# A change to a kernel

A Trainium2 kernel in Tile. Each change is traced through the code before it is run; then its result is given, and at the end why.

## The inputs

From the reference program:

~~~python
kernel_name = 'mk_adaln_ffn_d2_seqx_r2_0e5e32'
~~~

The reference program's inputs, by name, type and shape:

~~~text
x: float32 [32, 128, 1024]
itok_B_1_198: int32 [32]
itok_B_0_6: int32 [32]
L0_cond_weights: float32 [200, 128, 128]
L0_ffn_gate_w: float32 [64, 1024]
L0_ffn_wg: float32 [64, 1024, 384]
L0_ffn_wu: float32 [64, 1024, 384]
L0_ffn_wd: float32 [64, 384, 1024]
L1_cond_W: float32 [1024, 1024]
L1_cond_A: float32 [8, 16, 1024]
L1_cond_Bm: float32 [8, 1024, 16]
L1_cond_scalings: float32 [8]
L1_ffn_base_w: float32 [1024, 1024]
L1_ffn_base_b: float32 [1024]
L1_ffn_router_w: float32 [8, 1024]
L1_ffn_router_b: float32 [8]
L1_ffn_lora_A: float32 [8, 1024, 16]
L1_ffn_lora_B: float32 [8, 16, 1024]
~~~

## The kernel

This version passes the check below.

~~~python
from contextlib import ExitStack
import concourse.bass as bass
import concourse.tile as tile
from concourse import mybir
from concourse.masks import make_identity
from concourse._compat import with_exitstack
F32 = mybir.dt.float32
I32 = mybir.dt.int32
U32 = mybir.dt.uint32
AF = mybir.ActivationFunctionType
ALU = mybir.AluOpType
AX = mybir.AxisListType
PSUM = bass.MemoryType.PSUM
DRAM = bass.MemoryType.DRAM
P = 128
NB = 32
NT = NB * P
H = 1024
HC = H // P
E = 64
K = 8
I = 384
IC = I // P
CAP = 256
NJ = CAP // P
LOW = -3.0e38
LORA_SCALING = 2.0
E2 = 8
R = 16
GB = 4
NX = E2 * R + E2
NO = H + NX
BLOCKS = [(0, 388), (388, 776), (776, NO)]
PIECES = [(0, 126), (126, 320), (320, 512)]
BW = 388
NS = BLOCKS[1][1]
NA = NX + R
HH = HC // 2
KC = HC + 2
NQP = NB // 2
Q = 32
NQ = P // Q
W4 = H // NQ
@with_exitstack
def kernel_body(
    ctx: ExitStack,
    tc: tile.TileContext,
    x: bass.AP,
    cond: bass.AP,
    adapter: bass.AP,
    cond_w: bass.AP,
    x_q: bass.AP,
    gate_w: bass.AP,
    wg: bass.AP,
    wu: bass.AP,
    wd: bass.AP,
    WB: bass.AP,
    AT: bass.AP,
    scal: bass.AP,
    head_w: bass.AP,
    base_b: bass.AP,
    router_b: bass.AP,
    lora_B: bass.AP,
    out: bass.AP,
):
    nc = tc.nc
    dram = ctx.enter_context(tc.tile_pool(name="dram", bufs=1, space=DRAM))
    const = ctx.enter_context(tc.tile_pool(name="const", bufs=1))
    comb = ctx.enter_context(tc.tile_pool(name="comb", bufs=1))
    hbuf = dram.tile([NT + P, H], F32, name="hbuf")
    ybuf = dram.tile([NT + P, H], F32, name="ybuf")
    ranks = dram.tile([E, NB + 1, 2, P], F32, name="ranks")
    cwbuf = dram.tile([P, HC, NS], F32, name="cwbuf")
    ident = const.tile([P, P], F32, name="ident")
    make_identity(nc, ident)
    ones = const.tile([P, P], F32, name="ones")
    nc.gpsimd.memset(ones, 1.0)
    pcol = const.tile([P, 1], F32, name="pcol")
    nc.gpsimd.iota(
        pcol, pattern=[[0, 1]], base=0, channel_multiplier=1, allow_small_or_imprecise_dtypes=True
    )
    iota_t = const.tile([P, P], F32, name="iota_t")
    nc.gpsimd.iota(
        iota_t, pattern=[[1, P]], base=0, channel_multiplier=0, allow_small_or_imprecise_dtypes=True
    )
    row0 = const.tile([P, E], F32, name="row0")
    nc.gpsimd.iota(
        row0,
        pattern=[[NB + 1, E]],
        base=0,
        channel_multiplier=0,
        allow_small_or_imprecise_dtypes=True,
    )
    slotc = const.tile([P, NJ], F32, name="slotc")
    nc.gpsimd.iota(
        slotc,
        pattern=[[P, NJ]],
        base=0,
        channel_multiplier=1,
        allow_small_or_imprecise_dtypes=True,
    )
    quad = const.tile([P, 1], F32, name="quad")
    over = const.tile([P, NQ - 1], F32, name="over")
    for q in range(1, NQ):
        nc.vector.tensor_scalar(over[:, q - 1 : q], pcol, float(q * Q), None, ALU.is_ge)
    nc.vector.tensor_reduce(quad, over, AX.X, ALU.add)
    inquad = const.tile([P, 1], F32, name="inquad")
    nc.vector.tensor_scalar(inquad, quad, -float(Q), pcol, ALU.mult, ALU.add)
    mytok = const.tile([P, 1], F32, name="mytok")
    nc.vector.tensor_scalar(mytok, inquad, float(NQ), quad, ALU.mult, ALU.add)
    upon = const.tile([P, P], F32, name="upon")
    nc.vector.tensor_scalar(upon, iota_t, mytok, None, ALU.is_ge)
    order = const.tile([P, P], F32, name="order")
    nc.vector.tensor_scalar(order, iota_t, mytok, None, ALU.is_equal)
    qrow = const.tile([P, 1], F32, name="qrow")
    nc.vector.tensor_scalar(qrow, quad, float(P), None, ALU.mult)
    qmask = const.tile([P, NQ], F32, name="qmask")
    nc.vector.tensor_scalar(qmask, iota_t[:, 0:NQ], quad, None, ALU.is_equal)
    spread = const.tile([P, P], F32, name="spread")
    nc.gpsimd.iota(
        spread,
        pattern=[[0, NQ], [1, Q]],
        base=0,
        channel_multiplier=0,
        allow_small_or_imprecise_dtypes=True,
    )
    nc.vector.tensor_scalar(spread, spread, inquad, None, ALU.is_equal)
    cond_i = const.tile([P, NB], I32, name="cond_i")
    nc.sync.dma_start(cond_i, cond.to_broadcast([P, NB]))
    cond_rows = const.tile([P, NB], I32, name="cond_rows")
    nc.vector.tensor_scalar(cond_rows, cond_i, float(P), pcol, ALU.mult, ALU.add)
    adapter_i = const.tile([P, NB], I32, name="adapter_i")
    scal_bc = const.tile([P, E2], F32, name="scal_bc")
    adapter_rows = const.tile([P, NB], I32, name="adapter_rows")
    adapter_f = const.tile([P, NB], F32, name="adapter_f")
    smask = const.tile([P, NB, E2], F32, name="smask")
    own = const.tile([P, HC], F32, name="own")
    far = const.tile([P, 1], F32, name="far")
    rb_bc = const.tile([P, E2], F32, name="rb_bc")
    G_sb = comb.tile([P, NO], F32, name="G_sb")
    wpool = ctx.enter_context(ExitStack())
    wts = wpool.enter_context(tc.tile_pool(name="wts", bufs=2, side="right"))
    fpool = ctx.enter_context(ExitStack())
    fs = fpool.enter_context(tc.tile_pool(name="fs", bufs=1))
    pf = fpool.enter_context(tc.tile_pool(name="pf", bufs=1, space=PSUM))
    slot_tok = fs.tile([P, E * NJ], I32, name="slot_tok")
    slot_w = fs.tile([P, E * NJ], F32, name="slot_w")
    slot_row = fs.tile([P, E * NJ * NQ], I32, name="slot_row")
    upto = fs.tile([P, E, NB], F32, name="upto")
    def head_block(n):
        lo, hi = BLOCKS[n]
        hw = wts.tile([P, HC * BW], F32, name=f"hw_{n}", tag="wg")
        hw = hw[:, 0 : HC * (hi - lo)].rearrange("p (j o) -> p j o", j=HC)
        sync.dma_start(hw, head_w[:, lo:hi].rearrange("(j p) o -> p j o", p=P))
        return hw
    def left_block(u, k, tag):
        wb = wts.tile([P, 3, HC, P], F32, name=f"WB_{u}_{k}", tag=tag)
        sync.dma_start(wb, WB[:, 3 * k : 3 * k + 3, :, :])
        return [wb[:, d, :, :] for d in range(3)]
    def multiplied(n, d, hw, left, pool, tag, pe):
        w = BLOCKS[n][1] - BLOCKS[n][0]
        pcw = pool.tile([P, 512], F32, name=f"pcw_{n}_{d}", tag=tag)[:, 0:w]
        for j in range(HC):
            if j == HC // 2:
                yield
            pe.matmul(pcw, left[d][:, j, :], hw[:, j, :], start=(j == 0), stop=(j == HC - 1))
        yield pcw
    def kept(ins):
        tc.keep_in_program_order(ins)
        return ins
    class InOrder:
        def __init__(self, engine):
            self.engine = engine
        def __getattr__(self, name):
            op = getattr(self.engine, name)
            return lambda *args, **kw: kept(op(*args, **kw))
    dve, pe, act, pool, sync = (
        InOrder(e) for e in (nc.vector, nc.tensor, nc.scalar, nc.gpsimd, nc.sync)
    )
    def looked_up(es):
        n = len(es)
        u = es[0]
        some = upto[:, u : u + n, :]
        batch = fs.tile([P, n, NJ], F32, name=f"batch_{u}", tag="batch", bufs=3)
        rank = fs.tile([P, n, NJ], F32, name=f"rank_{u}", tag="rank", bufs=3)
        for j in range(NJ):
            past = fs.tile([P, n, NB], F32, name=f"past_{u}_{j}", tag="past")
            dve.tensor_scalar(past, some, slotc[:, j : j + 1], None, ALU.is_le)
            dve.tensor_reduce(batch[:, :, j], past, AX.X, ALU.add)
            dve.tensor_tensor(past, past, some, ALU.mult)
            dve.tensor_reduce(rank[:, :, j], past, AX.X, ALU.max)
            dve.tensor_scalar(
                rank[:, :, j], rank[:, :, j], -1.0, slotc[:, j : j + 1], ALU.mult, ALU.add
            )
        row = fs.tile([P, n, NJ], I32, name=f"row_{u}", tag="row", bufs=3)
        dve.tensor_tensor(
            row, batch, row0[:, u : u + n].unsqueeze(2).to_broadcast([P, n, NJ]), ALU.add
        )
        return {"u": u, "n": n, "batch": batch, "rank": rank, "row": row, "rk": None, "got": 0}
    def fetched(some, count):
        if some["rk"] is None:
            some["rk"] = fs.tile(
                [P, some["n"] * NJ, 2, P], F32, name=f"rkg_{some['u']}", tag="rkg"
            )
        for s in range(some["got"], some["got"] + count):
            kept(
                nc.gpsimd.indirect_dma_start(
                    out=some["rk"][:, s, :, :].rearrange("p i t -> p (i t)"),
                    out_offset=None,
                    in_=ranks.rearrange("e b i t -> (e b) (i t)"),
                    in_offset=bass.IndirectOffsetOnAxis(
                        ap=some["row"][:, s // NJ, s % NJ : s % NJ + 1], axis=0
                    ),
                )
            )
        some["got"] += count
    def found(some, lo, hi):
        u = some["u"] + lo
        n = (hi - lo) * NJ
        flat = some["batch"][:, lo:hi, :].rearrange("p e j -> p (e j)")
        rank = some["rank"][:, lo:hi, :].rearrange("p e j -> p (e j)")
        rk = some["rk"][:, lo * NJ : hi * NJ, :, :]
        hit = fs.tile([P, n, P], F32, name=f"hit_{u}", tag="hit")
        place = fs.tile([P, n], F32, name=f"place_{u}", tag="place")
        dve.tensor_tensor(
            hit, rk[:, :, 0, :], rank.unsqueeze(2).to_broadcast([P, n, P]), ALU.is_le
        )
        dve.tensor_reduce(place, hit, AX.X, ALU.add)
        yield
        dve.tensor_tensor(
            hit,
            iota_t.unsqueeze(1).to_broadcast([P, n, P]),
            place.unsqueeze(2).to_broadcast([P, n, P]),
            ALU.is_equal,
        )
        dve.tensor_tensor(hit, hit, rk[:, :, 1, :], ALU.mult)
        yield
        mine = slice(u * NJ, u * NJ + n)
        dve.tensor_reduce(slot_w[:, mine], hit, AX.X, ALU.add)
        empty = fs.tile([P, n], F32, name=f"empty_{u}", tag="empty")
        dve.tensor_scalar(empty, flat, float(NB), pcol, ALU.is_equal, ALU.mult)
        dve.tensor_tensor(place, place, empty, ALU.add)
        tok = fs.tile([P, n], F32, name=f"tok_{u}", tag="tok")
        dve.scalar_tensor_tensor(tok, flat, float(P), place, ALU.mult, ALU.add)
        quarter = fs.tile([P, n], F32, name=f"quarter_{u}", tag="quarter")
        dve.scalar_tensor_tensor(quarter, flat, float(NQ * P), place, ALU.mult, ALU.add)
        byq = fs.tile([P, n, NQ], F32, name=f"byq_{u}", tag="byq")
        dve.tensor_tensor(
            byq,
            quarter.unsqueeze(2).to_broadcast([P, n, NQ]),
            qmask.unsqueeze(1).to_broadcast([P, n, NQ]),
            ALU.mult,
        )
        dve.tensor_copy(slot_tok[:, mine], tok)
        some["byq"] = (u, n, byq)
    def rows_spread(some):
        u, n, byq = some["byq"]
        prow = pf.tile([P, 512], F32, name=f"prow_{u}", tag="prow")[:, 0 : n * NQ]
        pe.matmul(
            prow, spread, byq.rearrange("p s q -> p (s q)"), start=True, stop=True
        )
        some["prow"] = (slice(u * NJ * NQ, (u * NJ + n) * NQ), prow)
    def found_at_once(some, lo, hi):
        for _ in found(some, lo, hi):
            pass
    def placed(some):
        rows, prow = some["prow"]
        dve.tensor_scalar(slot_row[:, rows], prow, qrow, None, ALU.add)
    quarters = hbuf.rearrange("n (a w) -> (n a) w", a=NQ)
    def gathered(e):
        halves = []
        for j in range(NJ):
            xin = fs.tile([P, NQ, W4], F32, name=f"xin_{e}_{j}", tag="xin", bufs=4)
            for q in range(NQ):
                s = (e * NJ + j) * NQ + q
                kept(
                    nc.gpsimd.indirect_dma_start(
                        out=xin[:, q, :],
                        out_offset=None,
                        in_=quarters,
                        in_offset=bass.IndirectOffsetOnAxis(
                            ap=slot_row[:, s : s + 1], axis=0
                        ),
                    )
                )
            halves.append(xin)
        return halves
    ppool = ExitStack()
    pa_big = ppool.enter_context(tc.tile_pool(name="pa_big", bufs=4, space=PSUM))
    pa_sm = ppool.enter_context(tc.tile_pool(name="pa_sm", bufs=3, space=PSUM))
    with (
        tc.tile_pool(name="a1", bufs=1) as a1,
        tc.tile_pool(name="a6", bufs=6) as a6,
        tc.tile_pool(name="a2", bufs=2) as a2,
    ):
        xs, ws, hTs, hqs, plogs, tops, lefts_of, exs, masks, wts_of = ({} for _ in range(10))
        def loaded_batch(b):
            ws[b] = a6.tile([P, P], F32, name=f"w_{b}", tag="w_b")
            pool.indirect_dma_start(
                out=ws[b],
                out_offset=None,
                in_=cond_w,
                in_offset=bass.IndirectOffsetOnAxis(ap=cond_rows[:, b : b + 1], axis=0),
            )
            xs[b] = a6.tile([P, HC, P], F32, name=f"x_{b}", tag="x_q")
            queue = pool if 2 <= b < 6 else sync
            queue.dma_start(xs[b].rearrange("p j c -> p (j c)"), x_q[b])
        def carried(b):
            sync.dma_start(ybuf[b * P : (b + 1) * P, :], x[b])
        def mixed(b):
            hT = a2.tile([P, HC, P], F32, name=f"hT_{b}", tag="hT", bufs=4)
            x_b, w_b = xs.pop(b), ws.pop(b)
            for n in range(2):
                ph = pa_big.tile([P, HH, P], F32, name=f"ph_{b}_{n}", tag="big")
                for j in range(HH):
                    pe.matmul(ph[:, j, :], x_b[:, n * HH + j, :], w_b, start=True, stop=True)
                act.copy(hT[:, n * HH : (n + 1) * HH, :], ph)
            hTs[b] = hT
        def as_rows(b):
            hqs[b] = a2.tile([P, NQ, HC, Q], F32, name=f"hq_{b}", tag="hq", bufs=3)
            dve.transpose(
                hqs[b].rearrange("p b j c -> p j b c"),
                hTs[b].rearrange("p j (b i) -> p j b i", i=Q),
            )
        def stored(b):
            act.dma_start(
                hbuf[b * P : (b + 1) * P, :], hqs.pop(b).rearrange("p b j c -> p (b j c)")
            )
        def logits(b):
            g, t = divmod(b, GB)
            if t == 0:
                plogs[g] = pa_sm.tile([P, GB, E], F32, name=f"plog_{g}", tag="sm")
            hT = hTs[b]
            for j in range(HC):
                pe.matmul(
                    plogs[g][:, t, :],
                    hT[:, j, :],
                    gw_sb[:, j, :],
                    start=(j == 0),
                    stop=(j == HC - 1),
                )
        def topped(b):
            g, t = divmod(b, GB)
            if t == 0:
                tops[g] = a2.tile([P, GB, K], F32, name=f"top_{g}", tag="top")
                lefts_of[g] = a2.tile([P, GB, E], F32, name=f"left_{g}", tag="left")
            dve.max(tops[g][:, t, :], plogs[g][:, t, :])
            dve.match_replace(lefts_of[g][:, t, :], tops[g][:, t, :], plogs[g][:, t, :], LOW)
            if t == GB - 1:
                nmax = a2.tile([P, GB], F32, name=f"nmax_{g}", tag="nmax")
                dve.tensor_scalar(nmax, tops[g][:, :, 0], -1.0, None, ALU.mult)
                masks[g] = a2.tile([P, GB, E], F32, name=f"mask_{g}", tag="mask")
                dve.tensor_scalar(masks[g], lefts_of[g], LOW, None, ALU.is_equal)
                exs[g] = nmax
        def powers(g):
            nmax = exs[g]
            exs[g] = a2.tile([P, GB, E], F32, name=f"ex_{g}", tag="ex")
            for t in range(GB):
                act.activation(
                    exs[g][:, t, :], plogs[g][:, t, :], AF.Exp, bias=nmax[:, t : t + 1]
                )
        def weights_of(g):
            wt = a2.tile([P, GB, E], F32, name=f"wt_{g}", tag="wt")
            dve.tensor_tensor(wt, exs[g], masks[g], ALU.mult)
            wsum = a2.tile([P, GB], F32, name=f"wsum_{g}", tag="wsum")
            dve.tensor_reduce(wsum, wt, AX.X, ALU.add)
            rsum = a2.tile([P, GB], F32, name=f"rsum_{g}", tag="rsum")
            dve.reciprocal(rsum, wsum)
            dve.tensor_tensor(wt, wt, rsum.unsqueeze(2).to_broadcast([P, GB, E]), ALU.mult)
            wts_of[g] = wt
        def counted(g):
            mask, wt = masks[g], wts_of[g]
            pcnt = pf.tile([P, 512], F32, name=f"pcnt_{g}", tag="prow")
            pcnt = pcnt[:, 0 : GB * E].rearrange("p (t e) -> p t e", t=GB)
            pe.matmul(pcnt, ones, mask, start=True, stop=True)
            for t in range(GB):
                b = g * GB + t
                if b == 0:
                    dve.tensor_copy(upto[:, :, b], pcnt[:, t, :])
                else:
                    dve.tensor_tensor(upto[:, :, b], upto[:, :, b - 1], pcnt[:, t, :], ALU.add)
            for i in range(2):
                rk_sb = a2.tile([E, 2, 2, P], F32, name=f"rk_{g}_{i}", tag="rk")
                prk = pa_sm.tile([E, 2, 2, P], F32, name=f"prk_{g}_{i}", tag="sm")
                for t in range(2):
                    pe.matmul(prk[:, t, 0, :], mask[:, 2 * i + t, :], upon, start=True, stop=True)
                    pe.matmul(prk[:, t, 1, :], wt[:, 2 * i + t, :], order, start=True, stop=True)
                act.copy(rk_sb, prk)
                two = slice(g * GB + 2 * i, g * GB + 2 * i + 2)
                act.dma_start(ranks[:, two, :, :], rk_sb)
        def combined(n, d):
            lo, hi = BLOCKS[n]
            halves = multiplied(n, d, hws[n], lefts, pa_big, "big", pe)
            next(halves)
            yield
            pcw = next(halves)
            if d < HC:
                cw = fs.tile([P, BW], F32, name=f"cw_{n}_{d}", tag="cw", bufs=3)[:, 0 : hi - lo]
                act.copy(cw, pcw)
                act.dma_start(cwbuf[:, d, lo:hi], cw)
            else:
                act.copy(G_sb[:, lo:hi], pcw)
            yield
        loaded_batch(0)
        gw_sb = a1.tile([P, HC, E], F32, name="gw_sb")
        sync.dma_start(gw_sb.rearrange("p j e -> p (j e)"), gate_w)
        for b in range(1, 6):
            loaded_batch(b)
        zeros = a1.tile([P, 256], F32, name="zeros")
        dve.memset(zeros, 0.0)
        pad = a1.tile([E, 2, P], F32, name="pad")
        dve.memset(pad[:, 0, :], float(NT))
        dve.memset(pad[:, 1, :], 0.0)
        rest = [(0, d) for d in range(HC + 1)]
        copies = iter(range(NB))
        def some_rows():
            for _ in combined(*rest.pop(0)):
                pass
        for b in range(NB):
            mixed(b)
            if b >= 1:
                as_rows(b - 1)
                stored(b - 1)
            if b >= 2:
                logits(b - 2)
            if b >= 3:
                topped(b - 3)
            g, t = divmod(b - 7, GB)
            if t == 0 and g >= 0:
                powers(g)
                weights_of(g)
            elif t == 1 and g >= 0:
                counted(g)
            if b + 6 < NB:
                loaded_batch(b + 6)
            if b == 2:
                hws = {0: head_block(0)}
                lefts = left_block("a", 0, "wd")
            if b == 5:
                lefts += left_block("a", 1, "wd")
            if b == 9:
                lefts += left_block("a", 2, "wu")
            if b == 22:
                hws[1] = head_block(1)
            if b >= 10:
                carried(next(copies))
            if b in (8, 11, 14, 17, 20, 23, 26):
                some_rows()
            if b == 25:
                for buf in (hbuf, ybuf):
                    pool.dma_start(
                        buf[NT : NT + P, :].rearrange("p (n c) -> p n c", c=256),
                        zeros.unsqueeze(1).to_broadcast([P, H // 256, 256]),
                    )
                pool.dma_start(ranks[:, NB, :, :], pad)
        logits(NB - 2)
        counted(NB // GB - 2)
        as_rows(NB - 1)
        stored(NB - 1)
        topped(NB - 3)
        topped(NB - 2)
        some_rows()
        logits(NB - 1)
        topped(NB - 1)
        powers(NB // GB - 1)
        weights_of(NB // GB - 1)
        some_rows()
        counted(NB // GB - 1)
    part = {0: looked_up([0, 1, 2, 3])}
    fetched(part[0], 2 * NJ)
    nc.sync.dma_start(adapter_i, adapter.to_broadcast([P, NB]))
    nc.sync.dma_start(scal_bc, scal.to_broadcast([P, E2]))
    nc.sync.dma_start(rb_bc, router_b.to_broadcast([P, E2]))
    def batch_needs():
        dve.tensor_scalar(adapter_rows, adapter_i, float(P), pcol, ALU.mult, ALU.add)
        dve.tensor_copy(adapter_f, adapter_i)
        dve.tensor_tensor(
            smask,
            adapter_f.unsqueeze(2).to_broadcast([P, NB, E2]),
            iota_t[:, 0:E2].unsqueeze(1).to_broadcast([P, NB, E2]),
            ALU.is_equal,
        )
        dve.tensor_tensor(
            smask, smask, scal_bc.unsqueeze(1).to_broadcast([P, NB, E2]), ALU.mult
        )
        dve.tensor_scalar(own, iota_t[:, 0:HC], float(Q), inquad, ALU.mult, ALU.add)
        dve.tensor_scalar(far, quad, float(W4), None, ALU.mult)
        dve.tensor_scalar(own, own, far, None, ALU.add)
    with (
        tc.tile_pool(name="b1", bufs=1, reuse_waits="tile") as b1,
        tc.tile_pool(name="b2", bufs=2, reuse_waits="tile") as b2,
        ExitStack() as bpool,
    ):
        def columns(e, halves):
            xT = b2.tile([P, HC, CAP], F32, name=f"xT_{e}", tag="xT")
            for j in range(NJ):
                dve.transpose(
                    xT[:, :, j * P : (j + 1) * P].rearrange("p j (q r) -> p q j r", r=Q),
                    halves[j].rearrange("p q (j c) -> p q j c", c=Q),
                )
            return xT
        def loaded(e):
            wg_sb = wts.tile([P, HC * BW], F32, name=f"wg_{e}", tag="wg")
            queue = sync if e == 0 else nc.sync
            queue.dma_start(wg_sb[:, 0 : HC * I], wg[e])
            wg_sb = wg_sb[:, 0 : HC * I].rearrange("p (j i) -> p j i", j=HC)
            wu_sb = wts.tile([P, HC, I], F32, name=f"wu_{e}", tag="wu")
            queue.dma_start(wu_sb.rearrange("p j i -> p (j i)"), wu[e])
            if e == 0:
                for b in copies:
                    carried(b)
            wd_sb = wts.tile([P, IC, H], F32, name=f"wd_{e}", tag="wd")
            queue.dma_start(wd_sb.rearrange("p i h -> p (i h)"), wd[e])
            return wg_sb, wu_sb, wd_sb
        def weight_sums(e, wg_sb, wu_sb, right):
            b11, b21 = wg_sb[:, 0:HH, :], wg_sb[:, HH:HC, :]
            b12, b22 = wu_sb[:, 0:HH, :], wu_sb[:, HH:HC, :]
            t1, t2, t4 = (
                b1.tile([P, HH, I], F32, name=f"t{k}_{e}", tag=f"t{k}") for k in (1, 2, 4)
            )
            right.update({1: b11, 2: b21, 3: b22, 4: t4, 5: t1, 6: t2, 7: b12})
            yield dve.tensor_tensor(t1, b12, b11, ALU.subtract)
            yield dve.tensor_tensor(b12, b22, b12, ALU.subtract)
            yield dve.tensor_tensor(t2, b22, t1, ALU.subtract)
            yield dve.tensor_tensor(t4, b21, t2, ALU.subtract)
        def token_sums(e, xT, left):
            a11, a12 = xT[:, 0:HH, 0:P], xT[:, HH:HC, 0:P]
            a21, a22 = xT[:, 0:HH, P:CAP], xT[:, HH:HC, P:CAP]
            s1, s2, s4 = (
                b1.tile([P, HH, P], F32, name=f"s{k}_{e}", tag=f"s{k}") for k in (1, 2, 4)
            )
            left.update({1: a11, 2: a12, 3: s4, 4: a22, 5: s1, 6: s2, 7: a21})
            yield dve.tensor_tensor(s1, a21, a22, ALU.add)
            yield dve.tensor_tensor(a21, a11, a21, ALU.subtract)
            yield dve.tensor_tensor(s2, s1, a11, ALU.subtract)
            yield dve.tensor_tensor(s4, a12, s2, ALU.subtract)
        def product(into, k, left, right, js=range(HH), start=False, stop=False):
            for j in js:
                pe.matmul(
                    into,
                    left[k][:, j, :],
                    right[k][:, j, :],
                    start=(start and j == 0),
                    stop=(stop and j == HH - 1),
                    skip_group_check=True,
                )
        def bank(e, tag, width, bufs=1):
            return pb.tile([P, 512], F32, name=f"p{tag}_{e}", tag=tag, bufs=bufs)[:, 0:width]
        def kept_copy(e, name, src, width=I):
            out = b1.tile([P, width], F32, name=f"{name}_{e}", tag=name)
            act.copy(out, src)
            return out
        def sigmoid(e, name, gate):
            h = b1.tile([P, I], F32, name=f"{name}_{e}", tag=name)
            act.activation(h, gate, AF.Sigmoid)
            return h
        def added(one, other):
            dve.tensor_tensor(one, one, other, ALU.add)
            return one
        def weighed(e, j, h, up):
            s = e * NJ + j
            dve.scalar_tensor_tensor(h, h, slot_w[:, s : s + 1], up, ALU.mult, ALU.mult)
        def gated(e, x, p1, left, right, tokens, weights, downs):
            v = bank(e, "v", I)
            product(v, 5, left, right, start=True)
            p5 = kept_copy(e, "p5", v)
            late = e == 0
            for _ in range(0 if late else 2):
                next(weights, None)
            for _ in downs:
                pass
            product(x, 6, left, right)
            u2 = kept_copy(e, "u2", x)
            y = bank(e, "y", I)
            product(y, 2, left, right, start=True, stop=True)
            gate1 = added(p1, y)
            product(x, 7, left, right)
            u3 = kept_copy(e, "u3", x)
            h1 = sigmoid(e, "h1", gate1)
            next(tokens, None)
            if e == 0:
                rows_spread(part[0])
                placed(part[0])
            dve.tensor_tensor(h1, h1, gate1, ALU.mult)
            up2 = added(u3, p5)
            product(v, 3, left, right, stop=True)
            up1 = added(u2, v)
            weighed(e, 0, h1, up1)
            searched(e)
            product(x, 4, left, right, stop=True)
            h2 = sigmoid(e, "h2", x)
            gate2 = kept_copy(e, "gate2", x)
            dve.tensor_tensor(h2, h2, gate2, ALU.mult)
            weighed(e, 1, h2, up2)
            next(tokens, None)
            next(tokens, None)
            for _ in range(3 if late else 0 if e in find or e in look else 1):
                next(weights, None)
            return h1, h2
        def turned(e, j, h):
            pt = pb.tile([P, 4, P], F32, name=f"pth_{e}_{j}", tag="pth")
            for i in range(IC):
                pe.transpose(pt[:, i, :], h[:, i * P : (i + 1) * P], ident)
            hT = b1.tile([P, IC + j, P], F32, name=f"hT{j}_{e}", tag=f"hT{j}")
            act.copy(hT[:, 0:IC, :], pt[:, 0:IC, :])
            return hT
        def down_sums(e, wd_sb, right):
            b11, b12 = wd_sb[:, 0, 0:512], wd_sb[:, 0, 512:H]
            b21, b22 = wd_sb[:, 1, 0:512], wd_sb[:, 1, 512:H]
            t1, t2, t4 = (
                b1.tile([P, 512], F32, name=f"td{k}_{e}", tag=f"td{k}") for k in (1, 2, 4)
            )
            right.update({1: b11, 2: b21, 3: b22, 4: t4, 5: t1, 6: t2, 7: b12})
            yield dve.tensor_tensor(t1, b12, b11, ALU.subtract)
            yield dve.tensor_tensor(t2, b22, t1, ALU.subtract)
            yield dve.tensor_tensor(b12, b22, b12, ALU.subtract)
            yield dve.tensor_tensor(t4, b21, t2, ALU.subtract)
        def down(e, h, wd_sb, right, following, tokens, weights):
            def term(into, left, cols, start=False, stop=False):
                pe.matmul(into, left, cols, start=start, stop=stop, skip_group_check=True)
            third = [wd_sb[:, 2, 0:512], wd_sb[:, 2, 512:H]]
            hT0 = turned(e, 0, h[0])
            x1 = q1 = None
            if following is not None:
                x1 = bank(e + 1, "x", I, bufs=3)
                product(x1, 1, *following, range(0, HH // 2), start=True)
            x = bank(f"{e}d", "x", 512, bufs=3)
            term(x, hT0[:, 0, :], right[1], start=True)
            p1 = kept_copy(e, "p1d", x, 512)
            if following is not None:
                product(x1, 1, *following, range(HH // 2, HH))
            if e in place:
                rows_spread(part[place[e]])
            hT1 = turned(e, 1, h[1])
            if following is not None:
                q1 = kept_copy(e + 1, "p1", x1)
            s1, s2, s4 = (
                b1.tile([P, P], F32, name=f"sd{k}_{e}", tag=f"sd{k}") for k in (1, 2, 4)
            )
            dve.tensor_tensor(s1, hT1[:, 0, :], hT1[:, 1, :], ALU.add)
            dve.tensor_tensor(s2, s1, hT0[:, 0, :], ALU.subtract)
            dve.tensor_tensor(
                hT1[:, 0:4:3, :], hT0[:, 0:3:2, :], hT1[:, 0:3:2, :], ALU.subtract
            )
            dve.tensor_tensor(s4, hT0[:, 1, :], s2, ALU.subtract)
            if e in place:
                placed(part[place[e]])
            next(tokens, None)
            for _ in weights:
                pass
            o = [b2.tile([P, H], F32, name=f"o_{e}_{j}", tag=f"o{j}", bufs=1) for j in range(NJ)]
            y = bank(f"{e}d", "y", 512)
            term(y, hT0[:, 1, :], right[2], start=True)
            v = bank(f"{e}d", "v", 512)
            term(v, hT1[:, 2, :], third[1], start=True)
            term(x, s2, right[6])
            u2 = kept_copy(e, "u2d", x, 512)
            term(v, s1, right[5])
            p5 = kept_copy(e, "p5d", v, 512)
            term(y, hT0[:, 2, :], third[0], stop=True)
            term(x, hT1[:, 0, :], right[7])
            u3 = kept_copy(e, "u3d", x, 512)
            dve.tensor_tensor(o[0][:, 0:512], p1, y, ALU.add)
            term(v, s4, right[3])
            term(v, hT1[:, 3, :], third[1], stop=True)
            dve.tensor_tensor(o[1][:, 512:H], u3, p5, ALU.add)
            term(x, hT1[:, 1, :], right[4])
            term(x, hT1[:, 2, :], third[0], stop=True)
            dve.tensor_tensor(o[0][:, 512:H], u2, v, ALU.add)
            act.copy(o[1][:, 0:512], x)
            return x1, q1, o
        fetch, find, place, look = {}, {}, {}, {}
        for k in range(1, E // 4):
            for e, count in ((4 * k - 8, 4), (4 * k - 7, 4)):
                if k > 1:
                    fetch.setdefault(e, []).append((k, count))
            for e in (4 * k - 5, 4 * k - 4, 4 * k - 3):
                find.setdefault(max(e, 0), []).append(k)
            place[4 * k - 3] = k
            if k > 1:
                look[max(4 * k - 10, 0)] = k
        search = {}
        def searched(e):
            for k in find.get(e, ()):
                if k not in search:
                    search[k] = found(part[k], 0, 4)
                next(search[k], None)
            if e in look:
                part[look[e]] = looked_up(list(range(4 * look[e], 4 * look[e] + 4)))
        mine = loaded(0)
        left, right = {}, {}
        for d in range(HC + 1):
            step = combined(1, d)
            next(step)
            if d == 1:
                batch_needs()
            elif d == 2:
                found_at_once(part[0], 0, 1)
                rows_spread(part[0])
                placed(part[0])
                xin = gathered(0)
            elif d == 3:
                fetched(part[0], 2 * NJ)
                found_at_once(part[0], 1, 2)
                rows_spread(part[0])
                for _ in weight_sums(0, *mine[:2], right):
                    pass
                placed(part[0])
                halves = gathered(1)
                xT = columns(0, xin)
                for _ in token_sums(0, xT, left):
                    pass
            next(step)
        ppool.close()
        pb = bpool.enter_context(tc.tile_pool(name="pb", bufs=1, space=PSUM, reuse_waits="tile"))
        x1 = bank(0, "x", I, bufs=3)
        product(x1, 1, left, right, start=True)
        p1 = kept_copy(0, "p1", x1)
        found_at_once(part[0], 2, 4)
        part[1] = looked_up([4, 5, 6, 7])
        fetched(part[1], 4 * NJ)
        for e in range(E):
            wd_sb = mine[2]
            following = ({}, {})
            tokens = weights = iter(())
            if e + 1 < E:
                mine = loaded(e + 1)
                xT = columns(e + 1, halves)
                tokens = token_sums(e + 1, xT, following[0])
                weights = weight_sums(e + 1, *mine[:2], following[1])
            if 0 < e < E - 2:
                halves = gathered(e + 2)
            downs = {}
            h = gated(e, x1, p1, left, right, tokens, weights, down_sums(e, wd_sb, downs))
            if e == 0:
                halves = gathered(e + 2)
            left, right = following
            x1, p1, o = down(e, h, wd_sb, downs, following if e + 1 < E else None, tokens, weights)
            for j in range(NJ):
                s = e * NJ + j
                kept(
                    nc.gpsimd.indirect_dma_start(
                        out=ybuf,
                        out_offset=bass.IndirectOffsetOnAxis(ap=slot_tok[:, s : s + 1], axis=0),
                        in_=o[j],
                        in_offset=None,
                        compute_op=ALU.add,
                    )
                )
                if j == 0:
                    for k, count in fetch.get(e, ()):
                        fetched(part[k], count)
    fpool.close()
    c1 = ctx.enter_context(tc.tile_pool(name="c1", bufs=1, reuse_waits="tile"))
    c2 = ctx.enter_context(tc.tile_pool(name="c2", bufs=2, reuse_waits="tile"))
    pc_p = ctx.enter_context(tc.tile_pool(name="pc_p", bufs=4, space=PSUM, reuse_waits="tile"))
    pc_x = ctx.enter_context(tc.tile_pool(name="pc_x", bufs=1, space=PSUM, reuse_waits="tile"))
    pc_t = ctx.enter_context(tc.tile_pool(name="pc_t", bufs=2, space=PSUM, reuse_waits="tile"))
    X0 = c1.tile([P, KC, 2 * P], F32, name="X_0", tag="X")
    chan = c1.tile([P, 2, 512], F32, name="chan")
    BM = c1.tile([P, KC, 2, 512], F32, name="BM")
    pxw = [c1.tile([P, HC, NA], F32, name=f"pxw_{i}") for i in range(2)]
    step = c1.tile([P, HC], F32, name="step")
    dve.tensor_scalar(step, iota_t[:, 0:HC], float(P), None, ALU.mult)
    dve.tensor_tensor(
        chan.rearrange("p n (k c) -> p (n k) c", c=P),
        iota_t.unsqueeze(1).to_broadcast([P, HC, P]),
        step.unsqueeze(2).to_broadcast([P, HC, P]),
        ALU.add,
    )
    t1, t2, t4 = (c1.tile([P, KC // 2, 512], F32, name=f"ts{k}") for k in (1, 2, 4))
    def rows_of(k):
        return BM.rearrange("p (c k) n w -> p k c n w", k=2)[:, k]
    def map_sums(lo, hi):
        b11, b12 = rows_of(0)[:, :, 0, lo:hi], rows_of(0)[:, :, 1, lo:hi]
        b21, b22 = rows_of(1)[:, :, 0, lo:hi], rows_of(1)[:, :, 1, lo:hi]
        yield dve.tensor_tensor(t1[:, :, lo:hi], b12, b11, ALU.subtract)
        dve.tensor_tensor(t2[:, :, lo:hi], b22, t1[:, :, lo:hi], ALU.subtract)
        dve.tensor_tensor(b12, b22, b12, ALU.subtract)
        yield dve.tensor_tensor(t4[:, :, lo:hi], b21, t2[:, :, lo:hi], ALU.subtract)
    right = {
        1: rows_of(0)[:, :, 0, :],
        2: rows_of(1)[:, :, 0, :],
        3: rows_of(1)[:, :, 1, :],
        4: t4,
        5: t1,
        6: t2,
        7: rows_of(0)[:, :, 1, :],
    }
    def with_ones(d, lo, hi, src):
        dve.scalar_tensor_tensor(
            BM[:, d, :, lo:hi], chan[:, :, lo:hi], own[:, d : d + 1], src, ALU.is_equal, ALU.add
        )
    def loaded_x1(q, side):
        rows = ybuf[q * 2 * P : (q + 1) * 2 * P, :]
        xq = side.tile([P, 2 * NQ, W4], F32, name=f"xq_{q}", tag="xq", bufs=1)
        for a in range(NQ):
            nc.sync.dma_start(
                xq[a * Q : (a + 1) * Q, :, :],
                rows[:, a * W4 : (a + 1) * W4].rearrange("(q r) w -> r q w", r=Q),
            )
        return xq
    def own_maps(q):
        ab = c2.tile([P, 2, HC * R], F32, name=f"ab_{q}", tag="ab")
        for t in range(2):
            b = 2 * q + t
            pool.indirect_dma_start(
                out=ab[:, t, :],
                out_offset=None,
                in_=AT,
                in_offset=bass.IndirectOffsetOnAxis(ap=adapter_rows[:, b : b + 1], axis=0),
            )
        return ab
    def turned_x1(q, xq, side):
        X = X0 if q == 0 else side.tile([P, KC, 2 * P], F32, name=f"X_{q}", tag="X", bufs=1)
        for t in range(2):
            dve.transpose(
                X[:, 0:HC, t * P : (t + 1) * P].rearrange("p j (q r) -> p q j r", r=Q),
                xq[:, t * NQ : (t + 1) * NQ, :].rearrange("p q (j c) -> p q j c", c=Q),
            )
        return X
    def inner(q, X, ab):
        px = pc_x.tile([P, 2, NA], F32, name=f"px_{q}", tag="px")
        for t in range(2):
            act.copy(
                pxw[t][:, :, NX:NA], ab[:, t, :].rearrange("p (j r) -> p j r", j=HC)
            )
            for j in range(HC):
                pe.matmul(
                    px[:, t, :],
                    X[:, j, t * P : (t + 1) * P],
                    pxw[t][:, j, :],
                    start=(j == 0),
                    stop=(j == HC - 1),
                )
        pxs = c2.tile([P, 2, NX], F32, name=f"pxs_{q}", tag="pxs")
        act.copy(pxs, px[:, :, 0:NX])
        xm = c2.tile([P, 2, E2, R], F32, name=f"xm_{q}", tag="xm")
        dve.tensor_tensor(
            xm,
            px[:, :, NX:NA].unsqueeze(2).to_broadcast([P, 2, E2, R]),
            smask[:, 2 * q : 2 * q + 2, :].unsqueeze(3).to_broadcast([P, 2, E2, R]),
            ALU.mult,
        )
        return pxs, xm
    def turned_in(q, X, chunk, m):
        pt = pc_t.tile([P, 2, P], F32, name=f"pt_{q}_{chunk}", tag="pt")
        for t in range(2):
            pe.transpose(pt[:, t, :], m[:, t].rearrange("p e r -> p (e r)"), ident)
        act.copy(X[:, chunk, :], pt.rearrange("p t c -> p (t c)"))
    def corrected(q, X, pxs):
        pg = pc_x.tile([P, 2, NX], F32, name=f"pg_{q}", tag="pg")
        for t in range(2):
            pe.matmul(
                pg[:, t, :],
                X[:, HC + 1, t * P : (t + 1) * P],
                G_sb[:, 0:NX],
                start=True,
                stop=True,
            )
        return pg
    def routed(q, pxs, pg):
        dve.tensor_tensor(pxs, pxs, pg, ALU.add)
        lg = c2.tile([P, 2, E2], F32, name=f"lg_{q}", tag="lg")
        dve.tensor_tensor(
            lg, pxs[:, :, E2 * R : NX], rb_bc.unsqueeze(1).to_broadcast([P, 2, E2]), ALU.add
        )
        nmax = c2.tile([P, 2], F32, name=f"nmaxc_{q}", tag="nmaxc")
        dve.tensor_reduce(nmax, lg, AX.X, ALU.max, negate=True)
        ex = c2.tile([P, 2, E2], F32, name=f"exc_{q}", tag="exc")
        top = c2.tile([P, 2, 8], F32, name=f"topc_{q}", tag="topc")
        idx = c2.tile([P, 2, 8], U32, name=f"idxc_{q}", tag="idxc")
        for t in range(2):
            act.activation(ex[:, t, :], lg[:, t, :], AF.Exp, bias=nmax[:, t : t + 1])
        for t in range(2):
            dve.max(top[:, t, :], ex[:, t, :])
            dve.max_index(idx[:, t, :], top[:, t, :], ex[:, t, :])
        idxf = c2.tile([P, 2, 2], F32, name=f"idxfc_{q}", tag="idxfc")
        dve.tensor_copy(idxf, idx[:, :, 0:2])
        tsum = c2.tile([P, 2], F32, name=f"tsumc_{q}", tag="tsumc")
        dve.tensor_reduce(tsum, top[:, :, 0:2], AX.X, ALU.add)
        rtop = c2.tile([P, 2], F32, name=f"rtopc_{q}", tag="rtopc")
        dve.reciprocal(rtop, tsum)
        gv = c2.tile([P, 2, 2], F32, name=f"gv_{q}", tag="gv")
        dve.scalar_tensor_tensor(
            gv,
            top[:, :, 0:2],
            LORA_SCALING,
            rtop.unsqueeze(2).to_broadcast([P, 2, 2]),
            ALU.mult,
            ALU.mult,
        )
        pick = c2.tile([P, 2, 2, E2], F32, name=f"pick_{q}", tag="pick")
        for t in range(2):
            dve.tensor_tensor(
                pick[:, t],
                iota_t[:, 0:E2].unsqueeze(1).to_broadcast([P, 2, E2]),
                idxf[:, t, :].unsqueeze(2).to_broadcast([P, 2, E2]),
                ALU.is_equal,
            )
        dve.tensor_tensor(
            pick, pick, gv.unsqueeze(3).to_broadcast([P, 2, 2, E2]), ALU.mult
        )
        gate = c2.tile([P, 2, E2], F32, name=f"gate_{q}", tag="gate")
        dve.tensor_tensor(gate, pick[:, :, 0, :], pick[:, :, 1, :], ALU.add)
        mid = c2.tile([P, 2, E2, R], F32, name=f"mid_{q}", tag="mid")
        dve.tensor_tensor(
            mid,
            pxs[:, :, 0 : E2 * R].rearrange("p t (e r) -> p t e r", e=E2),
            gate.unsqueeze(3).to_broadcast([P, 2, E2, R]),
            ALU.mult,
        )
        return mid
    def token_sums2(q, X):
        A = X.rearrange("p (c k) t -> p k c t", k=2)
        a11, a12 = A[:, 0, :, 0:P], A[:, 1, :, 0:P]
        a21, a22 = A[:, 0, :, P : 2 * P], A[:, 1, :, P : 2 * P]
        s1, s2, s4 = (
            c1.tile([P, KC // 2, P], F32, name=f"ss{k}_{q}", tag=f"ss{k}") for k in (1, 2, 4)
        )
        dve.tensor_tensor(s1, a21, a22, ALU.add)
        dve.tensor_tensor(s2, s1, a11, ALU.subtract)
        dve.tensor_tensor(a21, a11, a21, ALU.subtract)
        dve.tensor_tensor(s4, a12, s2, ALU.subtract)
        return {1: a11, 2: a12, 3: s4, 4: a22, 5: s1, 6: s2, 7: a21}
    at = NX
    for lo, hi in PIECES[0:2]:
        for n in range(2):
            sync.dma_start(BM[:, 0:HC, n, lo:hi], cwbuf[:, :, at : at + hi - lo])
            at += hi - lo
    hw = head_block(2)
    lefts = left_block("b", 0, "wu")
    sync.dma_start(BM[:, HC, :, :].rearrange("p n c -> p (n c)"), lora_B)
    lefts += left_block("b", 1, "wd")
    for i in range(2):
        sync.dma_start(pxw[i][:, :, 0:NX], cwbuf[:, :, 0:NX])
    lefts += left_block("b", 2, "wd")
    xq = loaded_x1(0, c1)
    ab = own_maps(0)
    first = PIECES[2][0]
    at = NX
    for lo, hi in PIECES[0:2]:
        dve.tensor_copy(
            BM[:, HC + 1, :, lo:hi],
            G_sb[:, at : at + 2 * (hi - lo)].rearrange("p (n c) -> p n c", n=2),
        )
        at += 2 * (hi - lo)
    for c in range(HC):
        with_ones(c, 0, first, BM[:, c, :, 0:first])
    for _ in map_sums(0, first):
        pass
    for d in range(HC + 1):
        _, pcw = multiplied(2, d, hw, lefts, pc_p, "pp", pe)
        pcw = pcw.rearrange("p (n c) -> p n c", n=2)
        if d < HC:
            with_ones(d, first, 512, pcw)
        else:
            act.copy(BM[:, HC + 1, :, first:512], pcw)
        if d == 3:
            X = turned_x1(0, xq, c1)
        elif d == 4:
            pxs, xm = inner(0, X, ab)
            ab = own_maps(1)
        elif d == 5:
            turned_in(0, X, HC + 1, xm)
        elif d == 6:
            mid = routed(0, pxs, corrected(0, X, pxs))
        elif d == 7:
            turned_in(0, X, HC, mid)
    sums = map_sums(first, 512)
    next(sums)
    left = token_sums2(0, X)
    next(sums)
    wpool.close()
    c3 = ctx.enter_context(tc.tile_pool(name="c3", bufs=1, side="right", reuse_waits="tile"))
    bias = c3.tile([P, 2, 512], F32, name="bias")
    nc.sync.dma_start(bias.rearrange("p n c -> p (n c)"), base_b.to_broadcast([P, H]))
    dve.tensor_tensor(bias[:, 1, :], bias[:, 1, :], bias[:, 0, :], ALU.subtract)
    xq = loaded_x1(1, c3)
    for q in range(NQP):
        u = f"c{q}"
        more = q + 1 < NQP
        side = (c1, c3)[(q + 1) % 2]
        def product2(k):
            bank = pc_p.tile([P, 512], F32, name=f"pr_{u}_{k}", tag="pp")
            for c in range(KC // 2):
                pe.matmul(
                    bank, left[k][:, c, :], right[k][:, c, :], start=(c == 0), stop=(c == KC // 2 - 1)
                )
            return bank
        def summed(name, one, other, out=None):
            if out is None:
                out = c3.tile([P, 512], F32, name=f"{name}_{u}", tag=name)
            dve.tensor_tensor(out, one, other, ALU.add)
            return out
        o = [c3.tile([P, H], F32, name=f"out{t}_{u}", tag=f"out{t}", bufs=2) for t in range(2)]
        rows = [slice((2 * q + t) * P, (2 * q + t + 1) * P) for t in range(2)]
        if more:
            X = turned_x1(q + 1, xq, side)
        if q + 2 < NQP:
            xq = loaded_x1(q + 2, (c1, c3)[q % 2])
        p1 = summed("p1c", product2(1), bias[:, 0, :])
        u2 = summed("u2c", p1, product2(6))
        if more:
            pxs, xm = inner(q + 1, X, ab)
        if q + 2 < NQP:
            ab = own_maps(q + 2)
        p5 = summed("p5c", product2(5), bias[:, 1, :])
        u4 = summed("u4c", u2, p5)
        if more:
            turned_in(q + 1, X, HC + 1, xm)
        u3 = summed("u3c", u2, product2(7))
        summed("c22", u3, p5, o[1][:, 512:H])
        if more:
            mid = routed(q + 1, pxs, corrected(q + 1, X, pxs))
        summed("c11", p1, product2(2), o[0][:, 0:512])
        summed("c12", u4, product2(3), o[0][:, 512:H])
        nc.sync.dma_start(out[rows[0], :], o[0])
        if more:
            turned_in(q + 1, X, HC, mid)
        p4 = product2(4)
        if more:
            left = token_sums2(q + 1, X)
        summed("c21", u3, p4, o[1][:, 0:512])
        nc.sync.dma_start(out[rows[1], :], o[1])
def kernel(
    x,
    itok_B_1_198,
    itok_B_0_6,
    L0_cond_weights,
    L0_ffn_gate_w,
    L0_ffn_wg,
    L0_ffn_wu,
    L0_ffn_wd,
    L1_cond_W,
    L1_cond_A,
    L1_cond_Bm,
    L1_cond_scalings,
    L1_ffn_base_w,
    L1_ffn_base_b,
    L1_ffn_router_w,
    L1_ffn_router_b,
    L1_ffn_lora_A,
    L1_ffn_lora_B,
):
    import numpy as np
    import concourse.bacc as bacc
    from concourse.bass_utils import run_bass_kernel_spmd
    a = np.asarray
    base = a(L1_ffn_base_w).T
    head = np.concatenate(
        [a(L1_ffn_lora_A).transpose(1, 0, 2).reshape(H, E2 * R), a(L1_ffn_router_w).T]
        + [base[:, n * 512 + lo : n * 512 + hi] for lo, hi in PIECES for n in range(2)],
        axis=1,
    )
    def by_quarter(v):
        return v.reshape(NQ, HC, Q, -1).transpose(0, 2, 1, 3).reshape(P, HC, -1)
    lefts = np.concatenate(
        [
            a(L1_cond_W).reshape(HC, P, NQ, HC, Q).transpose(1, 3, 0, 2, 4).reshape(P, HC, HC, P),
            a(L1_cond_Bm).transpose(1, 0, 2).reshape(HC, P, 1, P).transpose(1, 2, 0, 3),
        ],
        axis=1,
    )
    ins = {
        "x": a(x),
        "cond": a(itok_B_1_198).reshape(1, NB),
        "adapter": a(itok_B_0_6).reshape(1, NB),
        "cond_w": a(L0_cond_weights).reshape(-1, Q, NQ).transpose(0, 2, 1).reshape(-1, P),
        "x_q": a(x).reshape(NB, P, NQ, HC, Q).transpose(0, 1, 3, 2, 4).reshape(NB, P, H),
        "gate_w": by_quarter(a(L0_ffn_gate_w).T).reshape(P, -1),
        "wg": np.stack([by_quarter(v) for v in a(L0_ffn_wg)]).reshape(E, P, -1),
        "wu": np.stack([by_quarter(v) for v in a(L0_ffn_wu)]).reshape(E, P, -1),
        "wd": a(L0_ffn_wd).reshape(E, IC, P, H).transpose(0, 2, 1, 3).reshape(E, P, -1),
        "WB": lefts,
        "AT": np.stack([by_quarter(v.T) for v in a(L1_cond_A)]).reshape(E2 * P, -1),
        "scal": a(L1_cond_scalings).reshape(1, -1),
        "head_w": head,
        "base_b": a(L1_ffn_base_b).reshape(1, H),
        "router_b": a(L1_ffn_router_b).reshape(1, E2),
        "lora_B": a(L1_ffn_lora_B).reshape(-1, H),
    }
    nc = bacc.Bacc("TRN2", target_bir_lowering=False, num_devices=1)
    arrays, args = {}, []
    for name, v in ins.items():
        v = np.ascontiguousarray(v)
        arrays[f"in_{name}"] = v
        args.append(
            nc.dram_tensor(
                f"in_{name}", v.shape, mybir.dt.from_np(v.dtype), kind="ExternalInput"
            ).ap()
        )
    args.append(nc.dram_tensor("out_y", (NT, H), F32, kind="ExternalOutput").ap())
    with tile.TileContext(nc) as tc:
        kernel_body(tc, *args)
    r = run_bass_kernel_spmd(nc, [arrays], core_ids=[0])
    return r.results[0]["out_y"].reshape(NB, P, H)
~~~

## The check

Each version is built for the chip and then run in the instruction-level simulator with its race detector on. The run must end, and the outputs must be finite and agree with the reference within bounds. A version can fail by a data race, a semaphore race, a deadlock, NaN or inf, wrong values, a read of memory that it has not written, or a refusal by the build. The simulator fills memory that was never written with NaN and refuses most reads of bytes that still belong to an earlier tile. Tile gives a tile its slot at its first write; tiles of one tag take their slots in the order in which the code first writes them, while other ready work may be reordered; a deadlock over slots is found when the kernel is built.

## Change 1, to the kernel above

~~~diff
--- before.py
+++ after.py
@@ -305,8 +305,8 @@
             xs[b] = a6.tile([P, HC, P], F32, name=f"x_{b}", tag="x_q")
             queue = pool if 2 <= b < 6 else sync
             queue.dma_start(xs[b].rearrange("p j c -> p (j c)"), x_q[b])
-        def carried(b):
-            sync.dma_start(ybuf[b * P : (b + 1) * P, :], x[b])
+        def carried(b, queue):
+            queue.dma_start(ybuf[b * P : (b + 1) * P, :], x[b])
         def mixed(b):
             hT = a2.tile([P, HC, P], F32, name=f"hT_{b}", tag="hT", bufs=4)
             x_b, w_b = xs.pop(b), ws.pop(b)
@@ -443,7 +443,7 @@
             if b == 22:
                 hws[1] = head_block(1)
             if b >= 10:
-                carried(next(copies))
+                carried(next(copies), sync)
             if b in (8, 11, 14, 17, 20, 23, 26):
                 some_rows()
             if b == 25:
@@ -501,14 +501,13 @@
             return xT
         def loaded(e):
             wg_sb = wts.tile([P, HC * BW], F32, name=f"wg_{e}", tag="wg")
-            queue = sync if e == 0 else nc.sync
+            queue = act if e == 0 else nc.sync
             queue.dma_start(wg_sb[:, 0 : HC * I], wg[e])
             wg_sb = wg_sb[:, 0 : HC * I].rearrange("p (j i) -> p j i", j=HC)
             wu_sb = wts.tile([P, HC, I], F32, name=f"wu_{e}", tag="wu")
             queue.dma_start(wu_sb.rearrange("p j i -> p (j i)"), wu[e])
             if e == 0:
-                for b in copies:
-                    carried(b)
+                queue = sync
             wd_sb = wts.tile([P, IC, H], F32, name=f"wd_{e}", tag="wd")
             queue.dma_start(wd_sb.rearrange("p i h -> p (i h)"), wd[e])
             return wg_sb, wu_sb, wd_sb
@@ -569,6 +568,9 @@
                 next(weights, None)
             for _ in downs:
                 pass
+            if e == 0:
+                placed(part[0])
+                stepped(e)
             product(x, 6, left, right)
             u2 = kept_copy(e, "u2", x)
             y = bank(e, "y", I)
@@ -578,9 +580,6 @@
             u3 = kept_copy(e, "u3", x)
             h1 = sigmoid(e, "h1", gate1)
             next(tokens, None)
-            if e == 0:
-                rows_spread(part[0])
-                placed(part[0])
             dve.tensor_tensor(h1, h1, gate1, ALU.mult)
             up2 = added(u3, p5)
             product(v, 3, left, right, stop=True)
@@ -680,11 +679,14 @@
             if k > 1:
                 look[max(4 * k - 10, 0)] = k
         search = {}
-        def searched(e):
+        def stepped(e):
             for k in find.get(e, ()):
                 if k not in search:
                     search[k] = found(part[k], 0, 4)
                 next(search[k], None)
+        def searched(e):
+            if e > 0:
+                stepped(e)
             if e in look:
                 part[look[e]] = looked_up(list(range(4 * look[e], 4 * look[e] + 4)))
         mine = loaded(0)
@@ -696,27 +698,32 @@
                 batch_needs()
             elif d == 2:
                 found_at_once(part[0], 0, 1)
+            elif d == 3:
+                found_at_once(part[0], 1, 2)
+            next(step)
+            if d in (2, 3):
                 rows_spread(part[0])
                 placed(part[0])
+            if d == 2:
                 xin = gathered(0)
+                fetched(part[0], 2 * NJ)
             elif d == 3:
-                fetched(part[0], 2 * NJ)
-                found_at_once(part[0], 1, 2)
-                rows_spread(part[0])
+                halves = gathered(1)
                 for _ in weight_sums(0, *mine[:2], right):
                     pass
-                placed(part[0])
-                halves = gathered(1)
                 xT = columns(0, xin)
                 for _ in token_sums(0, xT, left):
                     pass
-            next(step)
+            if d > 1:
+                for b in [b for b, _ in zip(copies, range(2))]:
+                    carried(b, act)
         ppool.close()
         pb = bpool.enter_context(tc.tile_pool(name="pb", bufs=1, space=PSUM, reuse_waits="tile"))
         x1 = bank(0, "x", I, bufs=3)
         product(x1, 1, left, right, start=True)
         p1 = kept_copy(0, "p1", x1)
         found_at_once(part[0], 2, 4)
+        rows_spread(part[0])
         part[1] = looked_up([4, 5, 6, 7])
         fetched(part[1], 4 * NJ)
         for e in range(E):
~~~

### Trace

1. The hunks, in order.
- `carried(b, queue)`: the ybuf copy takes its queue as an argument.
- The main loop calls `carried(next(copies), sync)`.
- `loaded(0)`: wg_0 and wu_0 are issued on `act`, wd_0 on `sync`. The loop that drained `copies` is removed.
- `gated`: for e == 0, `placed(part[0])` and `stepped(e)` come after `downs`. The later `rows_spread`/`placed` pair is removed.
- `searched` is split into `stepped` and the look-up part, and it steps only for e > 0.
- The d loop: `rows_spread`, `placed` and `gathered` move after `next(step)`, and the second `fetched(part[0], 2 * NJ)` moves to d == 2. For d > 1, up to two copies per trip go on `act`, drawn with `zip(copies, range(2))`.
- `rows_spread(part[0])` is added after `found_at_once(part[0], 2, 4)`.

2. Queue argument. Both callers of `carried` pass two arguments. DMA into DRAM from ACT is a plain HWDGE copy, fp32 to fp32 and 512 KiB per block, with no cast and no accumulate. It is legal there.

3. Slots for `loaded(0)`. Tag "wg" has two slots, first written by hw_0 and then hw_1, so wg_0 takes the slot of hw_0. The last reader of hw_0 is the final `some_rows()`. There are seven calls in the loop and two after it, nine in all, which matches `rest` with HC + 1 = 9 entries. Those PE matmuls precede in program order and need nothing from a later ACT instruction, so the ACT queue can wait for them. Tag "wu" holds only WB_a_2, so wu_0 takes the free second slot. Tag "wd" holds WB_a_0 and WB_a_1, so wd_0 waits for the release of WB_a_0 after `combined(1, 8)`. Does anything before that point need `sync` behind wd_0? hw_1 was issued at b == 22, the adapter, scal and router loads are traced before `loaded(0)`, and the remaining copies now sit on `act`. No cycle appears.

4. `prow`, one slot in `pf`. At d == 2, `found(0, 1)` sets byq, `next(step)` runs the second half of the product, then `rows_spread` writes prow and `placed` reads it. The d == 3 trip does the same for expert 1. The third write comes after `found_at_once(part[0], 2, 4)` and is read by `placed(part[0])` inside `gated(0)`. The next prow writer is `rows_spread(part[1])` in `down(1)`, because `place[1] = 1`. The tuple `some["prow"]` is read before it is replaced. The rows for u = 2 span 2·2·4 = 16 to (4+4)·4 = 32, and `gathered(2)` after `gated(0)` reads columns 16..23, which are already placed.

5. Fetches. `fetched(part[0], 2*NJ)` first fills rk entries 0..3. The moved call at d == 2 fills 4..7, and `found(2, 4)` reads 4..7 later. `found(1, 2)` reads entries 2..3, which come from the first call. The single "rkg" slot passes to part[1] after `found(2, 4)` has read part[0]. Every moved read has its writer ahead of it.

6. `stepped(0)`. For k = 1 the loop over e in (-1, 0, 1) gives find[0] = [1, 1] and find[1] = [1]. In `gated(0)` the generator of part[1] advances twice, and in `gated(1)` it finishes, which sets byq before `down(1)` calls `rows_spread(part[1])`. part[1] exists and has been fetched before the e loop. Tag "byq" is rewritten only in that third step, after the prow matmul for part[0]. `look[0]` is still served at e = 0 by the second part of `searched`. This order holds.

7. Is every block of ybuf still copied? `copies = iter(range(NB))` yields 0..31. The main loop takes one for b = 10..31, which is 22 values, blocks 0..21. Blocks 22..31, ten of them, are left for the d loop.
The new line is `for b in [b for b, _ in zip(copies, range(2))]`. `zip` pulls from its first argument before its second. After two pairs it pulls a third value from `copies`, then finds `range(2)` exhausted and stops. That third value is discarded, and `copies` is a shared iterator, so it does not come back.

8. Trips by hand.
- d = 2: pairs (22, 0) and (23, 1), then 24 is pulled and dropped.
- d = 3: 25 and 26 are carried, 27 is dropped.
- d = 4: 28 and 29 are carried, 30 is dropped.
- d = 5: 31 is carried, then `copies` is exhausted.
- d = 6, 7, 8: the list is empty.
Carried blocks are 22, 23, 25, 26, 28, 29 and 31. Blocks 24, 27 and 30, which are rows 3072..3199, 3456..3583 and 3840..3967, are never copied.

9. Does another line write those rows? The pad store covers only `buf[NT : NT + P, :]`. The expert scatter uses `compute_op=ALU.add` into ybuf, so it reads the old bytes and adds to them. It initialises nothing. The removed loop `for b in copies: carried(b)` was the line that covered all ten.

10. Consequence. ybuf is a DRAM tile that no earlier tile occupied, in a pool with bufs=1, so its unwritten rows hold the NaN fill. Where a token of batch 24 holds an expert slot, the scatter computes NaN + o = NaN. Regardless of routing, `loaded_x1(12, ...)` reads rows 3072..3327, which include all of block 24. If nothing stops the NaN at that read, `turned_x1` transposes it, and the Strassen-style sums and `product2` carry the NaN into `out`. The rows of the same pair, block 25, would then also go bad because `token_sums2` mixes both token halves. Blocks 26, 27, 30 and 31 are affected in the same way.
Would it rather be a refused read? The refusal described is for bytes that still belong to an earlier tile. Here the bytes are those of a DRAM tile read as float32 and were simply never written, so the NaN value is the visible sign.

11. Remaining places. `carried` on ACT and the accumulating scatters both touch ybuf, and Tile's dependency tracking on the tile orders them. The PSUM pool `ppool` closes after all nine steps, as before. `placed` in `gated(0)` is a DVE read of prow from PSUM with an SBUF pointer scalar, one PSUM tensor input, which is legal.

12. Weighing. Queues, slots and the moved search steps appear sound. The lost iterator values are certain on every schedule: three blocks of the residual are missing from ybuf, and their NaN fill reaches the reads of `loaded_x1`. A report worded as an unwritten read is the nearest alternative. The forecast is NaN.

Verdict before the run: it produces NaN or inf (chance of passing: 3 in 100).

### Result

The version produced NaN or inf.

~~~text
NonfiniteError: ybuf_64 has 32768 nan elements, 50%
~~~

## Trying a fix

Steps 7 and 8 found it: `zip(copies, range(2))` drops blocks 24, 27 and 30. Each `loaded_x1` read takes 256 rows by `W4` = 256, or 65536 elements; one missing block of 128 rows likely makes the 32768 NaN, 50%, that the message counts in `ybuf_64`.

~~~diff
--- before.py
+++ after.py
@@ -716,5 +716,5 @@
                     pass
             if d > 1:
-                for b in [b for b, _ in zip(copies, range(2))]:
+                for b in [b for _, b in zip(range(2), copies)]:
                     carried(b, act)
         ppool.close()
~~~

With `range(2)` first, `zip` stops before it takes a third block. Trips d = 2 to 6 then carry blocks 22 to 31, two each, and the last two trips find none. Every row of `ybuf` is written before the scatters. Three more copies on the ACT queue use no new slots. A second fault could still hide behind the NaN, but the moved searches, `prow` and weight slots hold by the code, so a pass is expected. Chance of passing: 93 in 100.

The patched version passed the check.

The pass bears out the cause, and the patch cures the fault: with `range(2)` first, all ten remaining blocks reach `ybuf`. It keeps all of the change and adds no ordering of its own. The moved searches and queues passed only together, so no hunk is proven alone, and the patched version was not run on a chip. The code shows no other place to mend.

## Why change 1 failed

The rule that decides is Python's: `zip` draws from its arguments in order, so a value already taken from an earlier argument is lost when a later one ends. Before the change, `for b in copies` drained the iterator with no bound. A chip would be harmed too: the rows would keep whatever DRAM held, with any expert results added to it, and `x` would be absent from the output of at least these batches.

The trace in hindsight. The forecast was right: steps 7 and 8 decided it, and their counts hold. Step 3 is false in "wd_0 waits for the release of WB_a_0 after `combined(1, 8)`": `left_block("a", 0, "wd")` holds d = 0, 1, 2, so its last reader in the d loop is `combined(1, 2)`. This does not touch the outcome. The result settles step 10's doubt between NaN and a refused read; its spread of NaN into the neighbouring blocks of `out` is not shown by the message. That step is also too broad where it says that block 26 is affected in the same way: `c11` is built from products 1 and 2, whose left operands `a11` and `a12` hold only block 26's own tokens, so columns 0 to 511 of block 26 would stay finite. The patched version shares the moved queues and search steps, which supports the conclusions of steps 4 to 6 and step 3's finding of no cycle.

To carry over. When a change takes batches from a shared iterator with `zip`, check the argument order and count what each trip consumes, because an iterator placed before the exhausted range loses one value per full batch, as long as it has one left.
